# A change to a kernel

A Trainium2 kernel in raw Bass. Each change is traced through the code before it is run; then its result is given, and at the end why.

## The inputs

From the reference program:

~~~python
kernel_name = 'mk_conv_attn_hybrid_d2_conv_nchw256_r2_5ba38e'
~~~

The reference program's inputs, by name, type and shape:

~~~text
x: float32 [2, 128, 32, 32]
L0_conv_wq: float32 [128, 128]
L0_conv_bq: float32 [128]
L0_conv_wk: float32 [128, 128]
L0_conv_bk: float32 [128]
L0_conv_wv: float32 [128, 128]
L0_conv_bv: float32 [128]
L0_conv_gamma: float32 [128]
L0_conv_beta: float32 [128]
L1_attn_Wqkv: float32 [128, 3072]
L1_attn_bqkv: float32 [3072]
L1_attn_W0: float32 [1024, 128]
L1_attn_b0: float32 [128]
L1_ffn_Wr: float32 [128, 8]
L1_ffn_br: float32 [8]
L1_ffn_W1: float32 [8, 128, 256]
L1_ffn_b1: float32 [8, 256]
L1_ffn_W2: float32 [8, 256, 128]
L1_ffn_b2: float32 [8, 128]
L1_ffn_gamma: float32 [128]
L1_ffn_beta: float32 [128]
~~~

## The kernel

This version passes the check below. Parts that the changes do not touch are left out, as marked.

~~~python
from contextlib import ExitStack
import concourse.bass as bass
# ... lines 3 to 8 stand in the diff
AX_X = mybir.AxisListType.X
P = 128
NEG = -1.0e30
BIG = 3.0e38
def build(nc, t):
    x_in, out = t["x"], t["out"]
    B, C, H, W = x_in.shape
    HW = H * W
    N = B * HW
    assert C == P and W == 32 and B == 2
    GN_SIZE = C // 32
    UNROLL = 4
    CONV_ITERS = N // P // UNROLL
    CHUNKS = HW // P
    D = C
    HEADS = t["L1_attn_Wqkv"].shape[1] // (3 * D)
    GROUP_AT = [0]
    for r in range(3):
        GROUP_AT.append(GROUP_AT[-1] + (HW - r + 2) // 3)
    SCORE_SCALE = float(D) ** -0.5
    TILES = HW // P
# ... lines 30 to 34 left out
    def segments(section, image):
        first_row = (2 * section + image) * HW
        pieces = []
        for r in range(3):
            lo, hi = GROUP_AT[r], GROUP_AT[r + 1]
            cuts = [lo] + [c for c in (512,) if lo < c < hi] + [hi]
            for a, b in zip(cuts, cuts[1:]):
                pieces.append((a, b - a, (first_row + r) % 3, (first_row + r) // 3 + a - lo))
        return pieces
    def groups(section, image):
        first_row = (2 * section + image) * HW
        return [(GROUP_AT[r], GROUP_AT[r + 1], (first_row + r) % 3, (first_row + r) // 3) for r in range(3)]
    ctx = ExitStack()
    with ctx:
        def sb(name, shape, dt=F32):
            return ctx.enter_context(nc.sbuf_tensor(name, shape, dt))
        def sem(name):
            return ctx.enter_context(nc.semaphore(name))
        ps = ctx.enter_context(nc.psum_tensor("ps", [P, 8 * 512], F32))
        def bank(n, lo=0, hi=512, rows=P):
            return ps[0:rows, n * 512 + lo:n * 512 + hi]
        def slot(n, lo=0, hi=1024):
            return ps[:, n * 1024 + lo:n * 1024 + hi]
        ident = sb("ident", [P, P])
        ident_b = sb("ident_b", [P, P], BF16)
# ... lines 60 to 62 left out
        head_sel = sb("head_sel", [3 * HEADS, HEADS, P], BF16)
        x = sb("x", [P, N])
        conv_w = sb("conv_w", [P, 3, C])
        conv_wT = sb("conv_wT", [P, 3, C])
# ... lines 67 to 70 left out
        VEC = {n: cols[:, i:i + 1] for i, n in enumerate(
# ... lines 72 to 75 left out
        wqkv = sb("wqkv", [P, 3, D, HEADS])
        bqkv = sb("bqkv", [P, 3, HEADS])
        bqkv_q = sb("bqkv_q", [P, 3, HEADS])
        w0 = sb("w0", [P, HEADS, D])
# ... lines 80 to 85 stand in the diff
        centred, squares = xg, keys
        vtok = sb("vtok", [P, 2, CHUNKS, C])
        conv_o = sb("conv_o", [P, N])
        x1 = sb("x1", [P, N])
        xn = sb("xn", [P, N])
        diagonals = sb("diagonals", [P, N])
        sd = sb("sd", [P, N // P])
# ... lines 93 to 113 stand in the diff
        diag_all = sb("diag_all", [P, HEADS * 2 * TILES])
        nmax_all = sb("nmax_all", [P, HEADS * 2 * TILES])
        sum_all = sb("sum_all", [P, HEADS * 2 * TILES])
# ... lines 117 to 119 left out
        aT = sb("aT", [3 * HEADS, 2, HW], BF16)
        vb = sb("vb", [P, 3, HEADS])
        vb_rest = sb("vb_rest", [P, 3, HEADS])
        vb3 = sb("vb3", [P, 3, 3, 3, HEADS], BF16)
# ... lines 124 to 130 stand in the diff
        mb = sb("mb", [P, 2])
# ... lines 132 to 141 left out
        mask_in = sem("mask_landed")
        conv_w_in, rows_in, wqkv_in, w0_in, ffn_in = (sem(n) for n in (
            "conv_w_landed", "rows_landed", "wqkv_landed", "w0_landed", "ffn_landed"))
        out_sem = sem("out_stored")
        consts, ident_made = sem("consts"), sem("ident_made")
        pool_step, dve_step, act_step = sem("pool_step"), sem("dve_step"), sem("act_step")
        gn_stats, gn_mean, gn_q, gn_var, gn_aff = (sem(n) for n in (
            "gn_stats", "gn_mean", "gn_q", "gn_var", "gn_aff"))
# ... lines 150 to 162 stand in the diff
            "fold_staged", "fold_T_ps", "fold_T_sb", "fold_m_ps", "fold_m_sb"))
        vb_ps, vb_sb, vbT_ps, vbT_sb = (sem(n) for n in ("vb_ps", "vb_sb", "vbT_ps", "vbT_sb"))
        def ln_sems(k):
# ... lines 166 to 178 stand in the diff
        t1_ready, t1_beta = sem("t1_ready"), sem("t1_beta")
        mb_ready, lg_ps, r_in, r_exp = (sem(n) for n in ("mb_ready", "logits_ps", "r_in", "r_exp"))
# ... lines 181 to 186 stand in the diff
            second = [("score", 1, n) for n in range(TILES)]
            if not last:
                second[3:3] = [("next keys", 0, 0), ("next queries", 0, 0)]
            return jobs + second
        PRE = 2
        PER_HEAD = 2 * TILES + 4
        SLOTS = 4
        block = ctx.enter_context(nc.Block())
        @block.sync
        def _(sp):
# ... lines 197 to 203 stand in the diff
                         t["L1_attn_bqkv"].rearrange("(j d h) -> d j h", j=3, h=HEADS)).then_inc(wqkv_in, 16)
            sp.dma_start(w1[:, :, :], t["L1_ffn_W1"].rearrange("e c f -> c e f")).then_inc(ffn_in, 16)
            sp.dma_start(w2[:, :, :, :],
                         t["L1_ffn_W2"].rearrange("e (g f) c -> f e g c", f=P)).then_inc(ffn_in, 16)
            sp.dma_start(wr[:, :], t["L1_ffn_Wr"]).then_inc(ffn_in, 16)
            sp.dma_start(br[:, :], t["L1_ffn_br"].rearrange("(a e) -> a e", a=1)).then_inc(ffn_in, 16)
            of = out.rearrange("b c h w -> c b (h w)")
            for n in range(4):
                sp.wait_ge(out_ready, n + 1)
                b, half = n // 2, n % 2
# ... lines 214 to 217 left out
        def _(pool):
            g = nc.gpsimd
            count = [0]
            def step(inst):
                inst.then_inc(pool_step, 1)
                count[0] += 1
                pool.wait_ge(pool_step, count[0])
# ... lines 225 to 239 left out
            for part in range(3):
                inst = g.affine_select(out=head_sel[:, :, :], in_=head_sel[:, :, :], compare_op=ALU.not_equal,
                                       fill=1.0, base=-part * HEADS, pattern=[[-1, HEADS], [0, P]],
                                       channel_multiplier=1)
                if part < 2:
                    step(inst)
# ... lines 246 to 258 stand in the diff
                    g.tensor_copy(xv[:, b, lo:hi], xn[:, tok:tok + hi - lo]).then_inc(xv_ready, 1)
            def head(h, last):
# ... lines 261 to 284 stand in the diff
                    e = pool.value_load(top_i[0:1, b, k:k + 1], min_val=0, max_val=E - 1)
                    g.tensor_copy(w1s[:, b, k, :], w1[:, bass.ds(e, 1), :].rearrange("p o f -> p (o f)"))\
                        .then_inc(w1_ready, 1)
        @block.scalar
        def _(act):
# ... lines 290 to 301 left out
            a.copy(cols[:, :], bank(1, 0, NROWS)).then_inc(cols_sb, 1)
# ... lines 303 to 305 left out
            a.activation(xg[:, HW:N], x[:, HW:N], ACT.Identity,
                         scale=st[:, 18:19], bias=st[:, 20:21]).then_inc(xg_ready[1], 1)
            act.wait_ge(cols_sb, 1)
            for n in range(4):
# ... lines 310 to 341 stand in the diff
            for n in range(4):
                a.activation(conv_o[:, n * 512:(n + 1) * 512], conv_o[:, n * 512:(n + 1) * 512], ACT.Relu,
                             scale=st[:, 30:31], bias=st[:, 31:32]).then_inc(bn_relu, 1)
# ... lines 345 to 351 left out
                a.activation(sd[:, :], sd[:, :], ACT.Sqrt).then_inc(LN[k]["sqrt"], 1)
# ... lines 353 to 389 stand in the diff
                act.wait_ge(aT_ps, b + 1)
                a.copy(aT[:, b, :], bank(6 + b, rows=3 * HEADS).bitcast(BF16)[:, 0:HW]).then_inc(aT_sb, 1)
# ... lines 392 to 394 left out
            a.activation(x1[:, :], t1[:, :], ACT.Identity, bias=VEC["L1_ffn_beta"]).then_inc(t1_beta, 1)
            act.wait_ge(r_in, 1)
            a.activation(rt[:, 2, :, :], rt[:, 1, :, :], ACT.Exp).then_inc(r_exp, 1)
# ... lines 398 to 402 left out
            for n in range(8):
                b, half, k = n // 4, n // 2 % 2, n % 2
# ... lines 405 to 417 left out
        def _(pe):
# ... lines 419 to 438 left out
            for n in range(2 * CHUNKS):
                last = mm(bank(n // 4, (n % 4) * P, (n % 4 + 1) * P), xg[:, n * P:(n + 1) * P],
                          conv_wT[:, 2, :], start=True, stop=True)
                if n % 4 == 3:
                    last.then_inc(v_ps, 1)
# ... lines 444 to 495 stand in the diff
            pe.wait_ge(vb_sb, 1)
            vbank = bank(7, rows=3 * HEADS).bitcast(BF16)
            for q in range(3):
                for half, js in ((0, (0, 1, 2)),):
                    for j in js:
                        n = 3 * q + j
                        tgt = (vbank if n < 8 else bank(6, rows=3 * HEADS).bitcast(BF16))
# ... lines 503 to 522 left out
            variances(0, 4)
# ... lines 524 to 561 stand in the diff
                    last = nc.tensor.transpose(tgt[:, n * P:(n + 1) * P],
                                               a3[:, b * TILES + n, :, :].rearrange("p a h -> p (a h)"), ident_b[:, :])
                last.then_inc(aT_ps, 1)
            pe.wait_ge(aT_sb, 2)
            for b in range(2):
                opened = set()
                for at, n, j, _ in segments(2, b):
                    for q in range(3):
                        first = at // 512 not in opened
                        opened.add(at // 512)
# ... lines 572 to 594 stand in the diff
            variances(1, 0)
# ... lines 596 to 604 left out
            def hidden(n):
                b, half, k = n // 4, n // 2 % 2, n % 2
# ... lines 607 to 635 left out
        def _(dve):
            v = nc.vector
            count = [0]
            def step(inst):
                inst.then_inc(dve_step, 1)
                count[0] += 1
                dve.wait_ge(dve_step, count[0])
# ... lines 643 to 668 left out
            v.tensor_scalar(xg[:, 0:HW], x[:, 0:HW], st[:, 17:18], st[:, 19:20],
                            ALU.mult, ALU.add).then_inc(xg_ready[0], 1)
            vflat = vtok[:, :, :, :].rearrange("p b n c -> p (b n c)")
# ... lines 672 to 702 stand in the diff
            dve.wait_ge(dve_step, count[0])
            step(v.bn_aggr(st[:, 24:26], bn6[:, :, :]))
            v.tensor_scalar(st[:, 26:27], st[:, 25:26], 1e-5, None, ALU.add).then_inc(bn_eps, 1)
# ... lines 706 to 716 left out
            for part in range(3):
                src = vb if part != 1 else vb_rest
# ... lines 719 to 744 left out
            def scale(k, var_bank, spread_bank, out_to):
# ... lines 746 to 749 left out
                for i in range(N // P):
                    inst = v.tensor_scalar(diagonals[:, i * P:(i + 1) * P], ident[:, :], sd[:, i:i + 1], None,
                                           ALU.mult)
                    if i % 4 == 3:
                        inst.then_inc(LN[k]["diag"], 1)
                for c in range(4):
                    dve.wait_ge(LN[k]["spread"], c + 1)
                    v.tensor_tensor(out_to[:, c * 512:(c + 1) * 512], centred[:, c * 512:(c + 1) * 512],
                                    bank(spread_bank + c), ALU.mult).then_inc(LN[k]["out"], 1)
# ... lines 759 to 790 stand in the diff
            def by_tile(tile):
# ... lines 792 to 797 left out
# ... lines 798 to 809 stand in the diff
                    lo, hi = GROUP_AT[r], GROUP_AT[r + 1]
                    v.scalar_tensor_tensor(t1[:, b * HW + r:(b + 1) * HW:3], slot(b, lo, hi), VEC["L1_attn_b0"],
# ... lines 812 to 897 left out
def kernel(**inputs):
# ... lines 899 to 904 left out
    for name in _INS:
        a = np.ascontiguousarray(inputs[name])
        arrays[f"in_{name}"] = a
        tensors[name] = nc.dram_tensor(f"in_{name}", a.shape, mybir.dt.from_np(a.dtype), kind="ExternalInput").ap()
    tensors["out"] = nc.dram_tensor("out_0", inputs["x"].shape, F32, kind="ExternalOutput").ap()
    _, _, h, w = inputs["x"].shape
    pair = np.arange(h * w * 49)
    row = pair // 49 // w + pair % 49 // 7 - 3
    col = pair // 49 % w + pair % 49 % 7 - 3
# ... lines 914 to 917 left out
    tensors["neighbours"] = nc.dram_tensor("neighbours", mask.shape, BF16, kind="ExternalInput").ap()
# ... lines 919 to 921 left out
~~~

## The check

Each version is built for the chip and then run in the instruction-level simulator with its race detector on. The run must end, and the outputs must be finite and agree with the reference within bounds. A version can fail by a data race, a semaphore race, a deadlock, NaN or inf, wrong values, a read of memory that it has not written, or a refusal by the build. The simulator fills memory that was never written with NaN and refuses most reads of bytes that still belong to an earlier tile. The race detector takes semaphore waits and drains, with what follows from them, as order. Queue order serves between TensorE's matmuls and transposes, except in the row-tile case below; on another engine it does not order a compute instruction's write after an earlier compute instruction's read, whatever the distance. It also counts as data races, when nothing orders them, two engines on one PSUM bank and 32-partition quadrant, reads included; two matmuls from different row tiles of one tiling mode into one bank and quadrant; and two Pool instructions in which different Q7 cores both read or both write the same 16 partitions, the cores being counted from each operand's start partition. A wait on an engine's compute instruction covers its earlier compute instructions. Most reads of SBUF or PSUM bytes last written under another tensor's name are refused, padding included.

## Change 1, to the kernel above

~~~diff
--- before.py
+++ after.py
@@ -3,6 +3,7 @@
 from concourse import mybir
 F32 = mybir.dt.float32
 BF16 = mybir.dt.bfloat16
+F32R = mybir.dt.float32r
 U32 = mybir.dt.uint32
 ALU = mybir.AluOpType
 ACT = mybir.ActivationFunctionType
@@ -80,6 +81,7 @@
         w1 = sb("w1", [P, E, FF])
         w2 = sb("w2", [P, E, FC, D])
         wr = sb("wr", [P, E])
+        score_scale = sb("score_scale", [P, 1])
         br = sb("br", [1, E])
         xg = sb("xg", [P, N])
         keys = sb("keys", [P, N])
@@ -93,21 +95,23 @@
         st = sb("st", [P, 64])
         bn6 = sb("bn6", [P, 4, 6])
         conv_q = sb("conv_q", [P, UNROLL, P])
-        scratch = sb("scratch", [P, 2, UNROLL * HW])
-        probs, probsT = (scratch[:, i, :].rearrange("p (u k) -> p u k", u=UNROLL) for i in range(2))
-        late = scratch[:, :, :].rearrange("p a k -> p (a k)")
+        with ExitStack() as early:
+            probs = early.enter_context(nc.sbuf_tensor("probs", [P, UNROLL, HW], F32))
+            probsT = early.enter_context(nc.sbuf_tensor("probsT", [P, UNROLL, HW], F32))
+        with ExitStack() as middle:
+            kT_hi, kT_lo, qT_hi, qT_lo = (
+                middle.enter_context(nc.sbuf_tensor(n, [P, 2, HW], F32R)) for n in ("kT_hi", "kT_lo", "qT_hi", "qT_lo"))
+        late_buf = sb("late", [P, 4 * N])
+        late = late_buf[:, :]
         negmax = sb("negmax", [P, UNROLL])
         maxima = sb("maxima", [P, UNROLL])
         psums = sb("psums", [P, UNROLL])
         precip = sb("precip", [P, UNROLL])
         otok = sb("otok", [P, UNROLL, C])
-        w_head = sb("w_head", [P, 3, D])
+        w_head = sb("w_head", [P, 2, 3, D])
         w_headT = sb("w_headT", [P, 3, D])
         fold = sb("fold", [P, HEADS, 3, D])
-        kq = sb("kq", [P, 2, 2, HW])
-        kT, qT = kq[:, 0, :, :], kq[:, 1, :, :]
-        neighbours = kq[:, :, :, :].rearrange("p a b n -> p (a b n)").bitcast(BF16)\
-            .rearrange("p (i k) -> p i k", k=HW)
+        neighbours = sb("neighbours_sb", [P, TILES, HW], BF16)
         exps = sb("exps", [P, 2, HW], BF16)
         diag_junk = sb("diag_junk", [P, P])
         diag8 = sb("diag8", [P, 2, TILES])
@@ -124,7 +128,7 @@
         vbT = sb("vbT", [3 * HEADS, 3, 3, P], BF16)
         xv = sb("xv", [P, 2, HW])
         xs = late[:, 3 * N:4 * N].rearrange("p (b n) -> p b n", b=2)
-        fold_h = sb("fold_h", [P, 2, 3, D])
+        fold_h = w_head
         sel_h = sb("sel_h", [3 * HEADS, 2, P], BF16)
         xs_flat = xs[:, :, :].rearrange("p b n -> p (b n)")
         t1 = late[:, 0:N]
@@ -150,13 +154,10 @@
         xg_ready = [sem(f"xg_ready{b}") for b in range(2)]
         wT_ps, wT_sb, cols_ps, cols_sb = (sem(n) for n in ("wT_ps", "wT_sb", "cols_ps", "cols_sb"))
         k_ps, k_sb, v_ps, v_sb = (sem(n) for n in ("k_ps", "k_sb", "v_ps", "v_sb"))
-        def per_tile(name):
-            return [sem(f"{name}{u}") for u in range(UNROLL)]
         cq_ps, cq_sb, cs_ps, cg_sb, cm_sb, ce_sb, ct_ps, ct_sb, co_ps, co_sb, cx_ps, cr_sb = (
             sem(n) for n in ("cq_ps", "cq_sb", "cs_ps", "cg_sb", "cm_sb", "ce_sb",
                              "ct_ps", "ct_sb", "co_ps", "co_sb", "cx_ps", "cr_sb"))
-        cx_sb = per_tile("cx_sb")
-        cmax_sb = sem("cmax_sb")
+        cx_sb, cmax_sb = sem("cx_sb"), sem("cmax_sb")
         gn_eps, gn_root, bn_eps, bn_root = (sem(n) for n in ("gn_eps", "gn_root", "bn_eps", "bn_root"))
         bn_aff, bn_relu, x1_ready = sem("bn_aff"), sem("bn_relu"), sem("x1_ready")
         f_stage, f_T_ps, f_T_sb, f_m_ps, f_m_sb = (sem(n) for n in (
@@ -166,13 +167,13 @@
             return {n: sem(f"ln{k}_{n}") for n in (
                 "mean", "centred", "square", "var", "eps", "sqrt", "diag", "spread", "out")}
         LN = [ln_sems(k) for k in range(3)]
-        staged, job_ps, job_done, tile_maxed, diag_full, diag_saved = (sem(n) for n in (
-            "w_head_staged", "job_ps", "job_done", "tile_maxed", "diag_full", "diag_saved"))
+        hi_ready, split_done = sem("hi_ready"), sem("split_done")
+        staged, job_ps, exp_done, tile_maxed, diag_full, diag_saved = (sem(n) for n in (
+            "w_head_staged", "job_ps", "exp_done", "tile_maxed", "diag_full", "diag_saved"))
         bq_ready = sem("bq_ready")
         a_exp, a_sum, a3_ready, aT_ps, aT_sb = (sem(n) for n in ("a_exp", "a_sum", "a3_ready", "aT_ps", "aT_sb"))
         xv_ready = sem("xv_ready")
         v_staged = [sem(f"v_staged{p}") for p in range(2)]
-        v_used = [sem(f"v_used{p}") for p in range(2)]
         ab_ps = [sem(f"ab_ps{b}") for b in range(2)]
         xs_sb = [sem(f"xs_sb{b}") for b in range(2)]
         xs_used = [sem(f"xs_used{b}") for b in range(2)]
@@ -181,6 +182,27 @@
         idx_ready, w1_ready, w2_ready = sem("idx_ready"), sem("w1_ready"), sem("w2_ready")
         h_ps, h_sb, y_ps, u_ready = (sem(n) for n in ("h_ps", "h_sb", "y_ps", "u_ready"))
         out_ready = sem("out_ready")
+        def conv_tile(it, u, lag):
+            v = (u - lag) % UNROLL
+            start = (u - lag) // UNROLL * UNROLL
+            if isinstance(it, int):
+                n = it * UNROLL + start + v
+                return (n, v) if 0 <= n < N // P else None
+            return it * UNROLL + (start + v), v
+        def conv_row(it, u, lag):
+            return it * (UNROLL // 2) + ((u - lag) // UNROLL * (UNROLL // 2) + (u - lag) % UNROLL // 2)
+        def at_row(it, u, lag, size):
+            row = conv_row(it, u, lag)
+            return slice(row * size, (row + 1) * size) if isinstance(it, int) else bass.ds(row * size, size)
+        def in_loop(eng, first, end, body, *tail):
+            for i in range(first):
+                body(i)
+            with eng.Fori(first, end) as i:
+                body(i)
+            for i in tail:
+                body(i)
+        def at_head(h):
+            return slice(h, h + 1) if isinstance(h, int) else bass.ds(h, 1)
         def head_jobs(last):
             jobs = [("score", 0, n) for n in range(TILES)]
             jobs[3:3] = [("keys", 1, 0), ("queries", 1, 0)]
@@ -197,7 +219,7 @@
             xf = x_in.rearrange("b c h w -> c b (h w)")
             for b in range(2):
                 sp.dma_start(x[:, b * HW:(b + 1) * HW], xf[:, b, :]).then_inc(x_in_sem[b], 16)
-            sp.dma_start(neighbours, t["neighbours"].rearrange("(i p) k -> p i k", p=P)).then_inc(mask_in, 16)
+            sp.dma_start(neighbours[:, :, :], t["neighbours"].rearrange("(i p) k -> p i k", p=P)).then_inc(mask_in, 16)
             sp.dma_start(wqkv[:, :, :, :],
                          t["L1_attn_Wqkv"].rearrange("c (j d h) -> c j d h", j=3, h=HEADS)).then_inc(wqkv_in, 16)
             sp.dma_start(bqkv[:, :, :],
@@ -246,13 +268,21 @@
                 else:
                     inst.then_inc(consts, 1)
             pool.wait_ge(wqkv_in, 32)
-            with pool.Fori(0, HEADS) as h:
-                pool.wait_ge(f_T_ps, h)
-                g.tensor_copy(w_head[:, :, :], wqkv[:, :, :, bass.ds(h, 1)].rearrange("p j d o -> p j (d o)"))\
+            def stage_fold(h):
+                if not (isinstance(h, int) and h == 0):
+                    pool.wait_ge(f_T_ps, h)
+                g.tensor_copy(w_head[:, 0, :, :], wqkv[:, :, :, at_head(h)].rearrange("p j d o -> p j (d o)"))\
                     .then_inc(f_stage, 1)
+            in_loop(pool, 1, HEADS, stage_fold)
+            step(g.memset(score_scale[:, :], SCORE_SCALE))
             g.tensor_scalar(bqkv_q[:, :, :], bqkv[:, :, :], SCORE_SCALE, None, ALU.mult).then_inc(bq_ready, 1)
             pool.wait_ge(f_T_ps, HEADS)
-            g.tensor_copy(w_head[:, :, :], wqkv[:, :, :, 0]).then_inc(staged, 1)
+            def stage(h):
+                src = wqkv[:, :, :, at_head(h)].rearrange("p j d o -> p j (d o)")
+                g.tensor_copy(w_head[:, 0, :, :], src).then_inc(staged, 1)
+                g.tensor_tensor(w_head[:, 1, :, :], src, score_scale[:, 0:1].broadcast_to([P, 3 * D])
+                                .rearrange("p (j d) -> p j d", j=3), ALU.mult).then_inc(staged, 1)
+            stage(0)
             pool.wait_ge(LN[0]["out"], 4)
             for b in range(2):
                 for lo, hi, _, tok in groups(2, b):
@@ -261,24 +291,24 @@
                 for b in range(2):
                     if b == 0 and not last:
                         pool.wait_ge(job_ps, PRE + h * PER_HEAD + 5)
-                        g.tensor_copy(w_head[:, :, :], wqkv[:, :, :, bass.ds(h + 1, 1)]
-                                      .rearrange("p j d o -> p j (d o)")).then_inc(staged, 1)
+                        stage(h + 1)
                     pool.wait_ge(diag_full, h * 2 + b + 1)
                     if last:
                         dst = diag_all[:, (2 * h + b) * TILES:(2 * h + b + 1) * TILES]
                     else:
                         dst = diag_all[:, bass.ds(h * (2 * TILES) + b * TILES, TILES)]
                     g.tensor_copy(dst, diag8[:, b, :]).then_inc(diag_saved, 1)
-            with pool.Fori(0, HEADS - 1) as h:
-                head(h, False)
-            head(HEADS - 1, True)
-            with pool.Fori(0, HEADS // 2) as h2:
+            in_loop(pool, 1, HEADS - 1, lambda h: head(h, isinstance(h, int) and h == HEADS - 1), HEADS - 1)
+            def stage_values(h2):
                 for p in range(2):
-                    pool.wait_ge(v_used[p], h2)
-                    g.tensor_copy(fold_h[:, p, :, :], fold[:, bass.ds(h2 * 2 + p, 1), :, :]
+                    if not (isinstance(h2, int) and h2 == 0):
+                        pool.wait_ge(xs_used[1], h2 * 2 + p - 1)
+                    pair = h2 * 2 + p
+                    g.tensor_copy(sel_h[:, p, :], head_sel[:, at_head(pair), :].rearrange("p o m -> p (o m)"))\
+                        .then_inc(v_staged[p], 1)
+                    g.tensor_copy(fold_h[:, p, :, :], fold[:, at_head(pair), :, :]
                                   .rearrange("p o j d -> p (o j) d")).then_inc(v_staged[p], 1)
-                    g.tensor_copy(sel_h[:, p, :], head_sel[:, bass.ds(h2 * 2 + p, 1), :]
-                                  .rearrange("p o m -> p (o m)")).then_inc(v_staged[p], 1)
+            in_loop(pool, 1, HEADS // 2, stage_values)
             pool.wait_ge(idx_ready, 2)
             for b in range(2):
                 for k in range(TOPK):
@@ -310,32 +340,38 @@
                 act.wait_ge(k_ps, n + 1)
                 a.activation(keys[:, n * 512:(n + 1) * 512], bank(4 + n), ACT.Identity,
                              bias=VEC["L0_conv_bk"]).then_inc(k_sb, 1)
-            with act.Fori(0, CONV_ITERS) as it:
+            def conv_step(it):
                 for u in range(UNROLL):
-                    act.wait_ge(cq_ps, it * UNROLL + (u + 1))
-                    a.activation(conv_q[:, u, :], slot(u, 0, P), ACT.Identity,
-                                 bias=VEC["L0_conv_bq"]).then_inc(cq_sb, 1)
-                for u in range(UNROLL):
-                    act.wait_ge(cm_sb, it * UNROLL + (u + 1))
-                    act.wait_ge(cr_sb, it * UNROLL)
-                    a.activation(probs[:, u, :], probs[:, u, :], ACT.Exp, bias=negmax[:, u:u + 1],
-                                 accum_out=psums[:, u:u + 1]).then_inc(ce_sb, 1)
-                for u in range(UNROLL):
-                    act.wait_ge(ct_ps, it * UNROLL + (u + 1))
-                    act.wait_ge(co_ps, it * UNROLL)
-                    a.copy(probsT[:, u, :], slot(u)).then_inc(ct_sb, 1)
-                for u in range(UNROLL):
-                    act.wait_ge(cx_ps, it * UNROLL + (u + 1))
-                    at = (u // 2) * HW + (u % 2) * P
-                    a.activation(conv_o[:, bass.ds(it * (2 * P) + at, P)], slot(u, 0, P), ACT.Identity,
-                                 bias=VEC["L0_conv_bv"]).then_inc(cx_sb[u], 1)
-            with act.Fori(0, HEADS) as h:
+                    exponentiate(it, u)
+                    if conv_tile(it, u, 4):
+                        n, v = conv_tile(it, u, 4)
+                        act.wait_ge(cx_ps, n + 1)
+                        a.activation(conv_o2[:, v % 2, at_row(it, u, 4, P)], slot(v, 0, P), ACT.Identity,
+                                     bias=VEC["L0_conv_bv"]).then_inc(cx_sb, 1)
+                    if conv_tile(it, u, 2):
+                        n, v = conv_tile(it, u, 2)
+                        act.wait_ge(ct_ps, n + 1)
+                        a.copy(probsT[:, v, :], slot(v)).then_inc(ct_sb, 1)
+                    if conv_tile(it, u, 0):
+                        n, v = conv_tile(it, u, 0)
+                        act.wait_ge(cq_ps, n + 1)
+                        a.activation(conv_q[:, v, :], slot(v, 0, P), ACT.Identity,
+                                     bias=VEC["L0_conv_bq"]).then_inc(cq_sb, 1)
+            def exponentiate(it, u):
+                if conv_tile(it, u, 2):
+                    n, v = conv_tile(it, u, 2)
+                    act.wait_ge(cm_sb, n + 1)
+                    a.activation(probs[:, v, :], probs[:, v, :], ACT.Exp, bias=negmax[:, v:v + 1],
+                                 accum_out=psums[:, v:v + 1]).then_inc(ce_sb, 1)
+            conv_o2 = conv_o[:, :].rearrange("p (b n) -> p b n", b=2)
+            in_loop(act, 1, CONV_ITERS, conv_step, CONV_ITERS)
+            def fold_head(h):
                 act.wait_ge(f_T_ps, h + 1)
-                act.wait_ge(f_m_ps, h)
                 a.copy(w_headT[:, :, :], bank(4, 0, 3 * D).rearrange("p (j d) -> p j d", j=3)).then_inc(f_T_sb, 1)
                 act.wait_ge(f_m_ps, h + 1)
-                a.copy(fold[:, bass.ds(h, 1), :, :].rearrange("p o j d -> p (o j) d"),
+                a.copy(fold[:, at_head(h), :, :].rearrange("p o j d -> p (o j) d"),
                        bank(5, 0, 3 * D).rearrange("p (j d) -> p j d", j=3)).then_inc(f_m_sb, 1)
+            in_loop(act, 1, HEADS, fold_head)
             act.wait_ge(bn_eps, 1)
             a.activation(st[:, 26:27], st[:, 26:27], ACT.Sqrt).then_inc(bn_root, 1)
             act.wait_ge(bn_aff, 1)
@@ -353,37 +389,33 @@
             squares_of(0)
             root(0)
             act.wait_ge(bq_ready, 1)
-            def project(kind, b, h, static):
+            def evacuate(kind, b, h, s):
                 section = 1 if "keys" in kind else 0
-                dst, bias, scale = (kT, bqkv, 1.0) if section else (qT, bqkv_q, SCORE_SCALE)
-                return section, dst, bias, scale
-            def evacuate(kind, b, h, s):
-                section, dst, bias, scale = project(kind, b, h, isinstance(h, int))
-                for i, (lo, hi, j, _) in enumerate(groups(section, b)):
-                    bb = bias[:, j, h:h + 1] if isinstance(h, int) else bias[:, j, bass.ds(h, 1)]
-                    inst = a.activation(dst[:, b, lo:hi], slot(s, lo, hi), ACT.Identity, scale=scale, bias=bb)
-                inst.then_inc(job_done, 1)
+                dst, bias = (kT_hi, bqkv) if section else (qT_hi, bqkv_q)
+                for lo, hi, j, _ in groups(section, b):
+                    a.activation(dst[:, b, lo:hi], slot(s, lo, hi), ACT.Identity, bias=bias[:, j, at_head(h)])\
+                        .then_inc(hi_ready, 1)
             for g, kind in enumerate(("keys", "queries")):
                 act.wait_ge(job_ps, g + 1)
                 evacuate(kind, 0, 0, g)
-            def head(h, last):
+            def head(h):
+                last = isinstance(h, int) and h == HEADS - 1
                 scores = 0
                 for n, (kind, b, tile) in enumerate(head_jobs(last)):
                     s = (PRE + n) % SLOTS
                     if kind == "score":
                         col = h * (2 * TILES) + scores
-                        at = slice(col, col + 1) if isinstance(h, int) else bass.ds(col, 1)
+                        at = at_head(col)
                         scores += 1
                         act.wait_ge(tile_maxed, h * (4 * TILES) + 2 * scores)
-                        act.wait_ge(job_done, h * PER_HEAD + PRE + n - 1)
-                        a.activation(exps[:, n % 2, :], slot(s), ACT.Exp, bias=nmax_all[:, at],
-                                     accum_out=sum_all[:, at]).then_inc(job_done, 1)
+                        if not (isinstance(h, int) and h == 0 and scores <= 2):
+                            act.wait_ge(exp_done, h * (2 * TILES) + scores - 2)
+                        a.activation(exps[:, scores % 2, :], slot(s), ACT.Exp, bias=nmax_all[:, at],
+                                     accum_out=sum_all[:, at]).then_inc(exp_done, 1)
                     else:
                         act.wait_ge(job_ps, PRE + h * PER_HEAD + n + 1)
                         evacuate(kind, b, h + 1 if "next" in kind else h, s)
-            with act.Fori(0, HEADS - 1) as h:
-                head(h, False)
-            head(HEADS - 1, True)
+            in_loop(act, 1, HEADS - 1, head, HEADS - 1)
             act.wait_ge(a_sum, 1)
             a.activation(a_all[:, :], a_rest[:, :], ACT.Exp).then_inc(a_exp, 1)
             for b in range(2):
@@ -444,52 +476,61 @@
             pe.wait_ge(k_sb, 4)
             pe.wait_ge(v_sb, 4)
             pe.wait_ge(mask_in, 16)
-            with pe.Fori(0, CONV_ITERS) as it:
+            def conv_step(it):
                 for u in range(UNROLL):
-                    pe.wait_ge(cx_sb[u], it)
-                    at = (u // 2) * HW + (u % 2) * P
-                    mm(slot(u, 0, P), conv_wT[:, 0, :], xg[:, bass.ds(it * (2 * P) + at, P)],
-                       start=True, stop=True).then_inc(cq_ps, 1)
-                for u in range(UNROLL):
-                    pe.wait_ge(cq_sb, it * UNROLL + (u + 1))
-                    for half in range(2):
-                        lo, hi = half * 512, (half + 1) * 512
-                        mm(slot(u, lo, hi), conv_q[:, u, :], keys[:, (u // 2) * HW + lo:(u // 2) * HW + hi],
-                           start=True, stop=False)
-                        last = mm(slot(u, lo, hi), ident_b[:, :],
-                                  neighbours[:, bass.ds(it * 2 + u % 2, 1), lo:hi].rearrange("p o k -> p (o k)"),
-                                  start=False, stop=True)
-                    last.then_inc(cs_ps, 1)
-                for u in range(UNROLL):
-                    pe.wait_ge(ce_sb, it * UNROLL + (u + 1))
-                    for k in range(CHUNKS):
-                        last = nc.tensor.transpose(slot(u, k * P, (k + 1) * P), probs[:, u, k * P:(k + 1) * P],
-                                                   ident[:, :])
-                    last.then_inc(ct_ps, 1)
-                for u in range(UNROLL):
-                    pe.wait_ge(ct_sb, it * UNROLL + (u + 1))
-                    for k in range(CHUNKS):
-                        last = mm(slot(u, 0, P), probsT[:, u, k * P:(k + 1) * P], vtok[:, u // 2, k, :],
-                                  start=(k == 0), stop=(k == CHUNKS - 1))
-                    last.then_inc(co_ps, 1)
-                for u in range(UNROLL):
-                    pe.wait_ge(co_sb, it * UNROLL + (u + 1))
-                    nc.tensor.transpose(slot(u, 0, P), otok[:, u, :], ident[:, :]).then_inc(cx_ps, 1)
-            for u in range(UNROLL):
-                pe.wait_ge(cx_sb[u], CONV_ITERS)
+                    if conv_tile(it, u, 1):
+                        n, v = conv_tile(it, u, 1)
+                        pe.wait_ge(cq_sb, n + 1)
+                        row = at_head(conv_row(it, u, 1))
+                        for half in range(2):
+                            lo, hi = half * 512, (half + 1) * 512
+                            mm(slot(v, lo, hi), conv_q[:, v, :], keys[:, (v % 2) * HW + lo:(v % 2) * HW + hi],
+                               start=True, stop=False)
+                            last = mm(slot(v, lo, hi), ident_b[:, :],
+                                      neighbours[:, row, lo:hi].rearrange("p o k -> p (o k)"),
+                                      start=False, stop=True)
+                        last.then_inc(cs_ps, 1)
+                    if conv_tile(it, u, 4):
+                        n, v = conv_tile(it, u, 4)
+                        pe.wait_ge(co_sb, n + 1)
+                        nc.tensor.transpose(slot(v, 0, P), otok[:, v, :], ident[:, :]).then_inc(cx_ps, 1)
+                    if conv_tile(it, u, 2):
+                        n, v = conv_tile(it, u, 2)
+                        pe.wait_ge(ce_sb, n + 1)
+                        for k in range(CHUNKS):
+                            last = nc.tensor.transpose(slot(v, k * P, (k + 1) * P), probs[:, v, k * P:(k + 1) * P],
+                                                       ident[:, :])
+                        last.then_inc(ct_ps, 1)
+                    if conv_tile(it, u, 0):
+                        n, v = conv_tile(it, u, 0)
+                        if conv_tile(it, u, 4):
+                            pe.wait_ge(cx_sb, conv_tile(it, u, 4)[0] + 1)
+                        mm(slot(v, 0, P), conv_wT[:, 0, :], xg2[:, v % 2, at_row(it, u, 0, P)],
+                           start=True, stop=True).then_inc(cq_ps, 1)
+                    if conv_tile(it, u, 3):
+                        n, v = conv_tile(it, u, 3)
+                        pe.wait_ge(ct_sb, n + 1)
+                        for k in range(CHUNKS):
+                            last = mm(slot(v, 0, P), probsT[:, v, k * P:(k + 1) * P], vtok[:, v % 2, k, :],
+                                      start=(k == 0), stop=(k == CHUNKS - 1))
+                        last.then_inc(co_ps, 1)
+            xg2 = xg[:, :].rearrange("p (b n) -> p b n", b=2)
+            in_loop(pe, 1, CONV_ITERS, conv_step, CONV_ITERS)
+            pe.wait_ge(cx_sb, N // P)
             pe.wait_ge(w0_in, 16)
-            with pe.Fori(0, HEADS) as h:
+            def fold_head(h):
                 pe.wait_ge(f_stage, h + 1)
-                pe.wait_ge(f_T_sb, h)
                 for j in range(3):
-                    last = nc.tensor.transpose(bank(4, j * D, (j + 1) * D), w_head[:, j, :], ident[:, :])
+                    last = nc.tensor.transpose(bank(4, j * D, (j + 1) * D), w_head[:, 0, j, :], ident[:, :])
                 last.then_inc(f_T_ps, 1)
                 pe.wait_ge(f_T_sb, h + 1)
-                pe.wait_ge(f_m_sb, h)
+                if not (isinstance(h, int) and h == 0):
+                    pe.wait_ge(f_m_sb, h)
                 for j in range(3):
                     last = mm(bank(5, j * D, (j + 1) * D), w_headT[:, j, :],
-                              w0[:, bass.ds(h, 1), :].rearrange("p o c -> p (o c)"), start=True, stop=True)
+                              w0[:, at_head(h), :].rearrange("p o c -> p (o c)"), start=True, stop=True)
                 last.then_inc(f_m_ps, 1)
+            in_loop(pe, 1, HEADS, fold_head)
             for h in range(HEADS):
                 last = mm(bank(6, 3 * h, 3 * h + 3), w0[:, h, :], bqkv[:, :, h], start=True, stop=True)
             last.then_inc(vb_ps, 1)
@@ -524,38 +565,45 @@
             spread(0, 0)
             pe.wait_ge(vbT_sb, 2)
             pe.wait_ge(LN[0]["out"], 4)
-            pe.wait_ge(staged, 1)
+            pe.wait_ge(staged, 2)
             def project(kind, b, s):
                 section = 1 if "keys" in kind else 0
                 for at, n, j, tok in segments(section, b):
-                    last = mm(slot(s, at, at + n), w_head[:, j, :], xn[:, tok:tok + n], start=True, stop=True)
+                    last = mm(slot(s, at, at + n), w_head[:, 1 - section, j, :], xn[:, tok:tok + n], start=True, stop=True)
                 last.then_inc(job_ps, 1)
             project("keys", 0, 0)
             project("queries", 0, 1)
-            def head(h, last_head):
+            def head(h):
+                zeroth, last_head = (isinstance(h, int) and h == k for k in (0, HEADS - 1))
+                scores = 0
+                order = head_jobs(False)
                 for n, (kind, b, tile) in enumerate(head_jobs(last_head)):
                     g = PRE + n
-                    if isinstance(h, int) or g >= SLOTS:
-                        pe.wait_ge(job_done, h * PER_HEAD + g - SLOTS + 1)
-                    else:
-                        pe.wait_ge(job_done, h * PER_HEAD)
+                    before = n - SLOTS
+                    if order[before][0] == "score" and not (zeroth and before < 0):
+                        pe.wait_ge(exp_done, h * (2 * TILES) + sum(o[0] == "score" for o in order[:before + 1])
+                                   if before >= 0 else
+                                   h * (2 * TILES) - sum(o[0] == "score" for o in order[before:]) + 1)
+                    elif before >= 0:
+                        pe.wait_ge(split_done, h * 4 + PRE + sum(o[0] != "score" for o in order[:before + 1]))
                     if kind == "score":
                         if tile == 0:
-                            pe.wait_ge(job_done, h * PER_HEAD + (PRE if b == 0 else PRE + 5))
+                            pe.wait_ge(split_done, h * 4 + PRE + 2 * b)
+                        rows_ = slice(tile * P, (tile + 1) * P)
                         for half in range(2):
-                            last = mm(slot(g % SLOTS, half * 512, (half + 1) * 512),
-                                      kT[:, b, tile * P:(tile + 1) * P], qT[:, b, half * 512:(half + 1) * 512],
-                                      start=True, stop=True)
+                            cols_ = slice(half * 512, (half + 1) * 512)
+                            tgt = slot(g % SLOTS, half * 512, (half + 1) * 512)
+                            mm(tgt, kT_hi[:, b, rows_], qT_hi[:, b, cols_], start=True, stop=False)
+                            mm(tgt, kT_hi[:, b, rows_], qT_lo[:, b, cols_], start=False, stop=False)
+                            last = mm(tgt, kT_lo[:, b, rows_], qT_hi[:, b, cols_], start=False, stop=True)
                         last.then_inc(job_ps, 1)
                     else:
                         if kind == "next keys":
-                            pe.wait_ge(staged, h + 2)
+                            pe.wait_ge(staged, h * 2 + 4)
                         project(kind, b, g % SLOTS)
-            with pe.Fori(0, HEADS - 1) as h:
-                head(h, False)
-            head(HEADS - 1, True)
+            in_loop(pe, 1, HEADS - 1, head, HEADS - 1)
             pe.wait_ge(a3_ready, 3)
-            pe.wait_ge(job_done, PRE + HEADS * PER_HEAD - 2)
+            pe.wait_ge(exp_done, HEADS * 2 * TILES)
             for b in range(2):
                 tgt = bank(6 + b, rows=3 * HEADS).bitcast(BF16)
                 for n in range(TILES):
@@ -572,23 +620,30 @@
                         mm(slot(b, at, at + n), vbT[:, j, q, :], aT[:, b, at:at + n], start=first, stop=False,
                            skip_group_check=True)
             pe.wait_ge(xv_ready, 6)
-            with pe.Fori(0, HEADS // 2) as h2:
+            def broadcast(h, p, b):
+                if not (isinstance(h, int) and h == 0):
+                    pe.wait_ge(xs_sb[b], h)
+                for half in range(2):
+                    last = mm(slot(2 + b, half * 512, (half + 1) * 512), sel_h[:, p, :],
+                              aT[:, b, half * 512:(half + 1) * 512], start=True, stop=True)
+                last.then_inc(ab_ps[b], 1)
+            def value_products(h, p, b):
+                pe.wait_ge(xs_sb[b], h + 1)
+                for at, n, j, _ in segments(2, b):
+                    last = mm(slot(b, at, at + n), fold_h[:, p, j, :], xs[:, b, at:at + n],
+                              start=False, stop=False, skip_group_check=True)
+                last.then_inc(xs_used[b], 1)
+            def values(h2):
                 for p in range(2):
-                    pe.wait_ge(v_staged[p], 2 * h2 + 2)
-                    for b in range(2):
-                        pe.wait_ge(xs_sb[b], 2 * h2 + p)
-                        for half in range(2):
-                            last = mm(slot(2 + b, half * 512, (half + 1) * 512), sel_h[:, p, :],
-                                      aT[:, b, half * 512:(half + 1) * 512], start=True, stop=True)
-                        last.then_inc(ab_ps[b], 1)
-                    for b in range(2):
-                        pe.wait_ge(xs_sb[b], 2 * h2 + p + 1)
-                        for at, n, j, _ in segments(2, b):
-                            last = mm(slot(b, at, at + n), fold_h[:, p, j, :], xs[:, b, at:at + n],
-                                      start=False, stop=False, skip_group_check=True)
-                        last.then_inc(xs_used[b], 1)
-                    last = mm(bank(4, 0, 2), ident[:, :], ident[:, 0:2], start=True, stop=True)
-                    last.then_inc(v_used[p], 1)
+                    h = h2 * 2 + p
+                    pe.wait_ge(v_staged[p], h2 * 2 + 2)
+                    broadcast(h, p, 0)
+                    if not (isinstance(h, int) and h == 0):
+                        value_products(h - 1, 1 - p, 1)
+                    broadcast(h, p, 1)
+                    value_products(h, p, 0)
+            in_loop(pe, 1, HEADS // 2, values)
+            value_products(HEADS - 1, 1, 1)
             for c in range(4):
                 pe.wait_ge(t1_ready, 3 if c < 2 else 6)
                 channel_means(1, c, t1, "mean", 4 + c)
@@ -672,31 +727,31 @@
             for n in range(4):
                 dve.wait_ge(v_ps, n + 1)
                 v.tensor_copy(vflat[:, n * 512:(n + 1) * 512], bank(n)).then_inc(v_sb, 1)
-            with dve.Fori(0, CONV_ITERS) as it:
+            def conv_step(it):
                 for u in range(UNROLL):
-                    dve.wait_ge(cs_ps, it * UNROLL + (u + 1))
-                    dve.wait_ge(ct_ps, it * UNROLL)
-                    v.tensor_scalar(probs[:, u, :], slot(u), 0.0, NEG, ALU.is_equal, ALU.mult)\
-                        .then_inc(cg_sb, 1)
-                    dve.wait_ge(v_sb, 4)
-                    dve.wait_ge(ce_sb, it * UNROLL)
-                    dve.wait_ge(cg_sb, it * UNROLL + (u + 1))
-                    v.tensor_tensor_reduce(out=probs[:, u, :], in0=slot(u), in1=probs[:, u, :],
-                                           scale=1.0, scalar=-BIG, op0=ALU.add, op1=ALU.max,
-                                           accum_out=maxima[:, u:u + 1]).then_inc(cmax_sb, 1)
-                    dve.wait_ge(cmax_sb, it * UNROLL + (u + 1))
-                    v.tensor_scalar(negmax[:, u:u + 1], maxima[:, u:u + 1], -1.0, None, ALU.mult)\
-                        .then_inc(cm_sb, 1)
-                for u in range(UNROLL):
-                    dve.wait_ge(ce_sb, it * UNROLL + (u + 1))
-                    v.reciprocal(precip[:, u:u + 1], psums[:, u:u + 1]).then_inc(cr_sb, 1)
-                for u in range(UNROLL):
-                    dve.wait_ge(co_ps, it * UNROLL + (u + 1))
-                    dve.wait_ge(cr_sb, it * UNROLL + (u + 1))
-                    v.tensor_scalar(otok[:, u, :], slot(u, 0, P), precip[:, u:u + 1], None, ALU.mult)\
-                        .then_inc(co_sb, 1)
-            for u in range(UNROLL):
-                dve.wait_ge(cx_sb[u], CONV_ITERS)
+                    if conv_tile(it, u, 1):
+                        n, w = conv_tile(it, u, 1)
+                        dve.wait_ge(cs_ps, n + 1)
+                        v.tensor_scalar(probs[:, w, :], slot(w), 0.0, NEG, ALU.is_equal, ALU.mult)\
+                            .then_inc(cg_sb, 1)
+                        dve.wait_ge(v_sb, 4)
+                        dve.wait_ge(cg_sb, n + 1)
+                        v.tensor_tensor_reduce(out=probs[:, w, :], in0=slot(w), in1=probs[:, w, :],
+                                               scale=1.0, scalar=-BIG, op0=ALU.add, op1=ALU.max,
+                                               accum_out=maxima[:, w:w + 1]).then_inc(cmax_sb, 1)
+                        dve.wait_ge(cmax_sb, n + 1)
+                        v.tensor_scalar(negmax[:, w:w + 1], maxima[:, w:w + 1], -1.0, None, ALU.mult)\
+                            .then_inc(cm_sb, 1)
+                    if conv_tile(it, u, 3):
+                        n, w = conv_tile(it, u, 3)
+                        dve.wait_ge(ce_sb, n + 1)
+                        v.reciprocal(precip[:, w:w + 1], psums[:, w:w + 1]).then_inc(cr_sb, 1)
+                        dve.wait_ge(co_ps, n + 1)
+                        dve.wait_ge(cr_sb, n + 1)
+                        v.tensor_scalar(otok[:, w, :], slot(w, 0, P), precip[:, w:w + 1], None, ALU.mult)\
+                            .then_inc(co_sb, 1)
+            in_loop(dve, 1, CONV_ITERS, conv_step, CONV_ITERS)
+            dve.wait_ge(cx_sb, N // P)
             for n in range(4):
                 v.bn_stats(bn6[:, n, :], conv_o[:, n * 512:(n + 1) * 512]).then_inc(dve_step, 1)
             count[0] += 4
@@ -759,32 +814,49 @@
             for c in range(4):
                 centre(0, c, x1, c)
             scale(0, 4, 0, xn)
-            def head(h, last):
-                scores = 0
-                for n, (kind, b, tile) in enumerate(head_jobs(last)):
-                    if kind != "score":
-                        continue
+            def remainder(kind, b, h, s, count_):
+                section = 1 if "keys" in kind else 0
+                hi_, lo_, bias = (kT_hi, kT_lo, bqkv) if section else (qT_hi, qT_lo, bqkv_q)
+                dve.wait_ge(hi_ready, count_ * 3 + 3)
+                for lo, hi, j, _ in groups(section, b):
+                    inst = v.scalar_tensor_tensor(lo_[:, b, lo:hi], slot(s, lo, hi), bias[:, j, at_head(h)],
+                                                  hi_[:, b, lo:hi].bitcast(F32), ALU.add, ALU.subtract)
+                inst.then_inc(split_done, 1)
+            for g, kind in enumerate(("keys", "queries")):
+                remainder(kind, 0, 0, g, g)
+            def head(h):
+                zeroth, last = (isinstance(h, int) and h == k for k in (0, HEADS - 1))
+                jobs = head_jobs(last)
+                order = [n for n in range(len(jobs)) if jobs[n][0] == "score"]
+                done_after = {2: 3, 5: 4, 12: 13, 15: 14}
+                scores = projected = 0
+                for n in order:
+                    kind, b, tile = jobs[n]
                     s = (PRE + n) % SLOTS
                     col = h * (2 * TILES) + scores
-                    at = slice(col, col + 1) if isinstance(h, int) else bass.ds(col, 1)
                     scores += 1
                     dve.wait_ge(job_ps, PRE + h * PER_HEAD + n + 1)
-                    v.tensor_reduce(nmax_all[:, at], slot(s), AX_X, ALU.max, negate=True).then_inc(tile_maxed, 1)
-                    if tile == 0:
+                    v.tensor_reduce(nmax_all[:, at_head(col)], slot(s), AX_X, ALU.max, negate=True)\
+                        .then_inc(tile_maxed, 1)
+                    if tile == 0 and not zeroth:
                         dve.wait_ge(diag_saved, h * 2)
-                    dve.wait_ge(tile_maxed, h * (4 * TILES) + 2 * scores - 2)
+                    if not (zeroth and n == 0):
+                        dve.wait_ge(tile_maxed, h * (4 * TILES) + 2 * scores - 2)
                     v.tensor_tensor_reduce(out=diag_junk[:, :], in0=slot(s, tile * P, (tile + 1) * P),
                                            in1=ident[:, :], scale=1.0, scalar=0.0, op0=ALU.mult, op1=ALU.add,
                                            accum_out=diag8[:, b, tile:tile + 1]).then_inc(tile_maxed, 1)
                     if tile == TILES - 1:
                         dve.wait_ge(tile_maxed, h * (4 * TILES) + 2 * scores)
                         v.tensor_copy(st[:, 42:43], st[:, 30:31]).then_inc(diag_full, 1)
-            with dve.Fori(0, HEADS - 1) as h:
-                head(h, False)
-            head(HEADS - 1, True)
+                    if n in done_after and done_after[n] < len(jobs) and jobs[done_after[n]][0] != "score":
+                        m = done_after[n]
+                        remainder(jobs[m][0], jobs[m][1], h + 1 if "next" in jobs[m][0] else h,
+                                  (PRE + m) % SLOTS, h * 4 + PRE + projected)
+                        projected += 1
+            in_loop(dve, 1, HEADS - 1, head, HEADS - 1)
             dve.wait_ge(diag_saved, 2 * HEADS)
             v.tensor_tensor(a_rest[:, :], diag_all[:, :], nmax_all[:, :], ALU.add).then_inc(a_sum, 1)
-            dve.wait_ge(job_done, PRE + HEADS * PER_HEAD - 2)
+            dve.wait_ge(exp_done, HEADS * 2 * TILES)
             step(v.reciprocal(sum_all[:, :], sum_all[:, :]))
             dve.wait_ge(a_exp, 1)
             step(v.tensor_tensor(a_all[:, :], a_all[:, :], sum_all[:, :], ALU.mult))
@@ -798,12 +870,13 @@
             step(v.tensor_tensor(by_tile(a_all), by_tile(a_rest), a3[:, :, 1, :], ALU.subtract))
             v.tensor_copy(a3[:, :, 2, :], by_tile(a_all)).then_inc(a3_ready, 1)
             dve.wait_ge(xv_ready, 6)
-            with dve.Fori(0, HEADS // 2) as h2:
-                for p in range(2):
-                    for b in range(2):
-                        dve.wait_ge(ab_ps[b], 2 * h2 + p + 1)
-                        dve.wait_ge(xs_used[b], 2 * h2 + p)
-                        v.tensor_tensor(xs[:, b, :], xv[:, b, :], slot(2 + b), ALU.mult).then_inc(xs_sb[b], 1)
+            def scale_tokens(h):
+                for b in range(2):
+                    dve.wait_ge(ab_ps[b], h + 1)
+                    if not (isinstance(h, int) and h == 0):
+                        dve.wait_ge(xs_used[b], h)
+                    v.tensor_tensor(xs[:, b, :], xv[:, b, :], slot(2 + b), ALU.mult).then_inc(xs_sb[b], 1)
+            in_loop(dve, 1, HEADS, scale_tokens)
             for b in range(2):
                 dve.wait_ge(xs_used[b], HEADS)
                 for r in range(3):
~~~

### Trace

1. Hunks in order.
   - Aliases and buffers: F32R alias; `score_scale` [P,1] added; `scratch` and `kq` become `probs`/`probsT`, then `kT_hi, kT_lo, qT_hi, qT_lo`, then `late`; `neighbours` gets its own buffer; `w_head` gains a plane and `fold_h` becomes its alias.
   - Semaphores: `cx_sb` becomes one semaphore, `job_done` becomes `exp_done`, `hi_ready` and `split_done` are new, `v_used` is dropped.
   - Helpers `conv_tile`, `conv_row`, `at_row`, `in_loop`, `at_head`.
   - SP: slice of the mask DMA.
   - Pool: staging with a scaled plane, values staging behind `xs_used[1]`.
   - ACT: skewed convolution, fold loop, projections into `*_hi`, exps.
   - PE: skewed convolution, fold loop, new slot waits, three-term scores, reordered value products.
   - DVE: skewed convolution, `remainder`, new `head`, `scale_tokens`.

2. Space. `probs` and `probsT` are 16 KiB each, the four split tensors 8 KiB each, and `late` 4*2048*4 = 32 KiB, so all three generations are 32 KiB, as `scratch` was. `neighbours_sb` is 8*1024*2 = 16 KiB, the size of the old `kq`. `w_head` grows by 1.5 KiB and the old `fold_h` of 3 KiB goes. There is no growth to total.

3. Convolution indices. With t = it*4+u, `conv_tile` gives n = t-lag and v = n%4. `in_loop(..., 1, CONV_ITERS, conv_step, CONV_ITERS)` runs it = 0 static, 1..3 in the loop, 4 static. At it=0, u=0 only lag 0 survives; at it=1, u=0 lag 4 gives n=0; at it=4, u=3 lag 4 gives n=15 and lag 0 gives 19, hence None. `conv_row` equals n//2, and the image is v%2 in `keys`, `xg2`, `vtok` and `conv_o2`. Each tile is thus covered once and consistently.

4. Can the skewed convolution stall? PE at step t needs `cq_sb` t (ACT, end of step t-1), `co_sb` t-3 (DVE step t-1), `ce_sb` t-1 (first in ACT step t, needing DVE step t-1), `cx_sb` t-3 (ACT step t, after the transpose PE has just issued), and `ct_sb` t-2 (ACT step t-1). Each points to something already issued or issuable, so there is no cycle.

5. Convolution hazards. Slot v passes PE, ACT, PE, DVE, ACT-signalled PE, and so on, each turn with a wait; its next tile waits for `cx_sb`. The dropped `ct_ps` wait before DVE rewrites `probs` is replaced by `cs_ps` n+1: PE issues that after the transposes of tile n-4, and a wait covers earlier ones. `negmax` of n is rewritten after DVE waited `ce_sb` for n-4 in step n-1. `precip` of n is rewritten after `ce_sb` n+1, whose ACT instruction follows `cx_sb` of n-4, which followed `co_sb` of n-4. All are ordered.

6. Fold loop. PE dropped `f_T_sb, h`, but trip h-1 waited `f_T_sb` at h. ACT dropped `f_m_ps, h`, but trip h-1 waited the same value. Pool's `f_T_ps, h` guards `w_head`. At h=0 nothing precedes. Closed.

7. Scaled staging. `step(g.memset(score_scale...))` completes before the multiply reads it, and the operands are SBUF, which GpSimd can reach. `staged` is 2 after `stage(0)` and 4 after `stage(1)`; PE waits 2, then `h * 2 + 4`. Pool rewrites only after `job_ps` reaches PRE+20h+5, which is job n=4, the last reader of the current head's weights.

8. Split operands. ACT writes hi as F32R with three `hi_ready` increments per projection. DVE waits `count_ * 3 + 3`, with counts 0, 1 and then h*4+2+projected, which matches ACT's order. DVE reads one PSUM tensor plus hi from SBUF, so the Vector rule in the Trainium skill of at most one PSUM tensor input is met. PE reads lo after `split_done` h*4+2 for b=0 and h*4+4 for b=1.

9. Job list. N = 2048 (four banks of 512), so HW=1024, TILES=8 and PER_HEAD=20. `head_jobs(False)`: n=0-2 scores, 3 keys, 4 queries, 5-9 scores, 10-12 scores, 13 next keys, 14 next queries, 15-19 scores. `head_jobs(True)`: the same through n=12, then n=13-17 are all scores, 18 jobs in all.

10. PE slot waits, head 0. n=0 waits `split_done` 2 by `tile == 0`, which also frees slots 0 and 1 for n=2 and n=3, where no slot wait is emitted. n=4: `exp_done` 1. n=7: before=3 is keys, `split_done` 3. n=8: 4. n=17: before=13, `split_done` 2+3=5. n=18: 6. n=19: before=15, twelve scores, `exp_done` 12. All are reached.

11. A middle head, h=1. n=0: `order[-4]` is a score, so the wait is 16-4+1=13, the count for job 16 of head 0. n=3: 16. n=17: `split_done` 4+5=9. DVE's order in a normal head is score 2, remainder 3, score 5, remainder 4, score 12, remainder 13, score 15, remainder 14. By remainder 13 of head 1 the total is 2+4+3=9. Good.

12. Last head, h=H-1 with H=HEADS. Question: does `order = head_jobs(False)` still describe what PE looks back at? The loop enumerates `head_jobs(last_head)`, 18 entries, but indexes `order[before]`. For n=16, before=12 is a score in both lists, so `exp_done` is right. For n=17, before=13: `order[13][0]` is "next keys", while the last head's own job 13 is a score. The first test is false, and `elif before >= 0` emits `pe.wait_ge(split_done, h * 4 + PRE + sum(o[0] != "score" for o in order[:before + 1]))`. Non-scores among indices 0..13 are 3, 4 and 13, so the sum is 3 and the wait value is 4(H-1)+5.

13. What does `split_done` reach? Its only increment is `inst.then_inc(split_done, 1)`, once per `remainder`. Two come before the heads and four from each of the H-1 normal heads. In the last head, `done_after` at n=2 and n=5 gives remainders for jobs 3 and 4; at n=12 and n=15 the entries 13 and 14 exist (less than 18), but `jobs[...][0] != "score"` is false. Total: 2+4(H-1)+2 = 4(H-1)+4, one short.

14. Consequence. PE stops before the score of n=17, tile 7 of image 1. DVE waits `job_ps` PRE+20h+18 for that score, never issued; ACT waits `tile_maxed` behind it; Pool waits `diag_full` for b=1. No engine can raise `split_done` again, so the stall holds on every schedule.

15. Earlier faults? `exps` reuse waits `exp_done` two scores back. For `*_hi` reuse, ACT waits `job_ps` of the new projection, which follows all readers of image b on PE. `neighbours` is now read under its own name. Value products lie beyond the hang; their staging waits `xs_used[1]` at h2*2+p-1, matching the reordering.

16. Weighing. The hang in steps 12-14 is certain and independent of timing; nothing found before it is a race or an unwritten read. The remaining uncertainty is builder acceptance of the F32R operands, against which no printed line speaks. Forecast: the run should stop in the last head with PE waiting on `split_done` one above its final value.

Verdict before the run: it deadlocks (chance of passing: 3 in 100).

### Result

The version deadlocked.

~~~text
DeadlockException: Deadlock detected!
simulate(): machine quiescent with 28 timeline(s) still parked — deadlock:
  core 0 I-179: parked on SemWait { wait: SyncWait { sync_type: semaphore, id: 192, ant_name: Some("diag_full"), wait_mode: sem_ge_imm, wait_value: Some(16), wait_reg: None }, receive_overhead_ns: 35 }
  core 0 I-1857: parked on SemWait { wait: SyncWait { sync_type: semaphore, id: 187, ant_name: Some("split_done"), wait_mode: sem_ge_imm, wait_value: Some(33), wait_reg: None }, receive_overhead_ns: 29 }
[cut]
~~~

## Trying a fix

Step 12 found it. The second line of the cut message, `split_done` at 33, is PE's wait before job 17 with h=7, against the 32 of step 13; `diag_full` at 16 is Pool behind it. The lookback must use the list its own head runs.

~~~diff
--- before.py
+++ after.py
@@ -577,8 +577,8 @@
                 zeroth, last_head = (isinstance(h, int) and h == k for k in (0, HEADS - 1))
                 scores = 0
-                order = head_jobs(False)
                 for n, (kind, b, tile) in enumerate(head_jobs(last_head)):
                     g = PRE + n
                     before = n - SLOTS
+                    order = head_jobs(last_head and before >= 0)
                     if order[before][0] == "score" and not (zeroth and before < 0):
                         pe.wait_ge(exp_done, h * (2 * TILES) + sum(o[0] == "score" for o in order[:before + 1])
~~~

Job 17 of the last head now waits for `exp_done` 7*16+12 = 124, the exp of job 13, which used the same slot. Negative lookbacks keep the 20-job list, and other heads keep their waits. No buffer or count grows. The risk left is the tail that the stall hid: the reordered value products, the reused `w_head` and the accuracy of the three-term scores. The printed counts there close, so passing is likely. Chance of passing: 80 in 100.

The patched version passed the check.

The pass confirms that the last head finishes and that the tail, value products and three-term scores hold in the simulator; the patched version was not run on a chip. The patch cures the fault. Only the wait before job 17 of the last head changes, and it is the one that slot 3 needs, so no overlap and no part of the change is given up. Choosing the list inside the two count expressions alone would not do: the test before them would still take job 13 for a projection, and the wait for `split_done` 32 would end the hang without waiting for the exp of job 13, which reads slot 3.

## Why change 1 failed

A wait above a semaphore's final count never ends, and a slot's wait has to cover the reads of the slot's previous job, through the semaphore that this job raises or through one whose count follows from those reads. The rule comes from the code. Before the change `job_done` rose once per job of either kind, so one formula served both lists. A chip would hang too (not run); the Trainium skill's page on debugging hangs lists an unsatisfiable semaphore wait as a cause.

The trace in hindsight. The forecast of a deadlock was right. Steps 12 and 13 decided it, and step 14's stalled Pool wait is printed too. The doubt in step 16 about F32R operands is settled: the version was built and simulated, and the patched version passes with the same operands. The value-product reordering that step 15 treated briefly also stands in the patched version.

To carry over. When a slot wait picks its semaphore and count from a job list, check that the list is the one that iteration really runs, and compare the last head's wait values with the total increments its shorter list produces.
